# A change to a kernel

A Trainium2 kernel in raw Bass. Each change is traced through the code before it is run; then its result is given, and at the end why.

## The inputs

From the reference program:

~~~python
kernel_name = 'mk_vit_tower_cls_d2_tok_img1024_r4_a6e81d'
~~~

The reference program's inputs, by name, type and shape:

~~~text
x: float32 [64, 3, 84, 84]
cls_tok: float32 [1, 1, 256]
L0_tok_pixel_masks: float32 [4, 1, 168, 168]
L0_tok_conv_w: float32 [256, 3, 14, 14]
L0_tok_class_emb: float32 [256]
L0_tok_la_ln_q_g: float32 [256]
L0_tok_la_ln_q_b: float32 [256]
L0_tok_la_wq: float32 [256, 256]
L0_tok_la_ln_kv_g: float32 [256]
L0_tok_la_ln_kv_b: float32 [256]
L0_tok_la_wkv: float32 [256, 512]
L0_tok_la_proj_w: float32 [256, 256]
L0_tok_la_proj_b: float32 [256]
L0_tok_ga_ln_q_g: float32 [256]
L0_tok_ga_ln_q_b: float32 [256]
L0_tok_ga_wq: float32 [256, 256]
L0_tok_ga_ln_kv_g: float32 [256]
L0_tok_ga_ln_kv_b: float32 [256]
L0_tok_ga_wkv: float32 [256, 512]
L0_tok_ga_proj_w: float32 [256, 256]
L0_tok_ga_proj_b: float32 [256]
L0_tok_mod_w: float32 [256, 256]
L0_tok_mod_b: float32 [256]
L0_attn_W_in: float32 [512, 256]
L0_attn_b_in: float32 [512]
L0_attn_W_s: float32 [256, 256]
L0_attn_b_s: float32 [256]
L0_attn_W_o: float32 [256, 256]
L0_attn_b_o: float32 [256]
L0_ffn_weight: float32 [256, 256]
L1_attn_basis_w: float32 [64, 256]
L1_attn_core: float32 [64, 64]
L1_attn_head_residual: float32 [16, 64, 64]
L1_attn_v_w: float32 [256, 256]
L1_attn_v_b: float32 [256]
L1_attn_o_w: float32 [256, 256]
L1_attn_o_b: float32 [256]
L1_ffn_gate_w: float32 [8, 256]
L1_ffn_ln_gamma: float32 [256]
L1_ffn_ln_beta: float32 [256]
L1_ffn_fc1s: float32 [8, 1024, 256]
L1_ffn_b1s: float32 [8, 1024]
L1_ffn_fc2s: float32 [8, 256, 1024]
L1_ffn_b2s: float32 [8, 256]
~~~

## The kernel

This version passes the check below. Parts that the changes do not touch are left out, as marked.

~~~python
from contextlib import ExitStack
import numpy as np
import concourse.bass as bass
from concourse import mybir
F32 = mybir.dt.float32
ALU = mybir.AluOpType
ACT = mybir.ActivationFunctionType
AX = mybir.AxisListType
P = 128
C = 256
KC = C // P
IMAGES, PATCH, SIDE, CS = 64, 14, 6, 3
# ... lines 13 to 91 left out
def build(nc, x_d, convw_d, cols_d, cons_d, tokw_d, layw_d, exp_d, b1_d, b2_d, out):
    ctx = ExitStack()
    with ctx:
# ... lines 95 to 98 left out
        bank = [ctx.enter_context(nc.psum_tensor(f"bank{i}", [P, 512], F32)) for i in range(8)]
# ... lines 100 to 246 left out
        S = {}
# ... lines 248 to 343 left out
        def _(pe):
            mm = pe.matmul
            def keep_warm(b, n):
                for _ in range(n):
                    mm(bank[b][:, 0:C], zeros[:, 0:P], zeros[:, :], start=True, stop=True)
# ... lines 349 to 471 left out
                    pe.wait_ge(s("qk_dve"), 4)
                    pe.wait_ge(s("qk_act"), 4)
                for m in range(KC):
                    for k in range(KC):
                        for g in range(4):
                            hh = 4 * m + g
                            i = mm(tail_0[w][g * DH:(g + 1) * DH, m * P:(m + 1) * P],
                                   tw["wv"][:, k, hh * DH:(hh + 1) * DH], ctxT[:, k, w * P:(w + 1) * P, hh],
                                   start=(k == 0), stop=(k == KC - 1))
                i.then_inc(s("tail_pe"), 1)
            def project(to, w_, src, w, width):
                for m in range(KC):
                    for k in range(KC):
                        i = mm(to[:, m * width:(m + 1) * width], w_[:, k, m * P:(m + 1) * P],
                               src[:, k, w * width:(w + 1) * width], start=(k == 0), stop=(k == KC - 1))
                i.then_inc(s("tail_pe"), 1)
            def local_proj(w):
                pe.wait_ge(s("tail_dve"), tail_dve("aggT", w))
                project(tail_1[w], tw["proj"], aggT, w, P)
            def local_major(w):
                pe.wait_ge(s("tail_dve"), tail_dve("local", w))
                for k in range(KC):
                    i = pe.transpose(tail_2[w][:, k * P:(k + 1) * P], localT[:, k, w * P:(w + 1) * P], ident)
                i.then_inc(s("tail_pe"), 1)
                project(tail_0[w], tw["mod"], localT, w, P)
            def local_back(w):
                pe.wait_ge(s("tail_dve"), tail_dve("lox", w))
                for k in range(KC):
                    i = pe.transpose(tail_2[w][:, k * P:(k + 1) * P], lox[:, w, k * P:(k + 1) * P], ident)
                i.then_inc(s("tail_pe"), 1)
            def global_scores(w):
                pe.wait_ge(s("lnlT_ready"), KC * (w + 1))
                for k in range(KC):
                    i = mm(tail_1[w][0:H8, 0:P], c_qk[:, k, :], lnlT[:, k, w * P:(w + 1) * P],
                           start=(k == 0), stop=(k == KC - 1))
                i.then_inc(s("tail_pe"), 1)
            def global_values(w):
                pe.wait_ge(s("h0T_act"), KC * (w + 1))
                project(tail_0[w], tw["gwv"], lnlT, w, P)
            def global_spread(w):
                pe.wait_ge(s("tail_dve"), tail_dve("gattn", w))
                for m in range(KC):
                    i = mm(tail_1[w][:, m * P:(m + 1) * P], heads8[:, m, :],
                           gattn[:, 2, w * P:(w + 1) * P], start=True, stop=True)
                i.then_inc(s("tail_pe"), 1)
            def global_proj(w):
                pe.wait_ge(s("tail_dve"), tail_dve("gagg", w))
                project(tail_1[w], tw["gproj"], gaggT, w, GI)
            def ternary_mean():
                pe.wait_ge(s("w_abs_ready"), 1)
                pe.wait_ge(s("h0_ready"), 1)
                mm(bank[0][:, 0:1], mean_m, w_abs, start=True, stop=True).then_inc(s("w_mean_done"), 1)
            h0T_v = h0T[:, :, :, :].rearrange("p k i t -> p k (i t)")
            def tokens_major(g):
                pe.wait_ge(s("cls_set"), KC)
                pe.wait_ge(s("h0T_act"), KC * (g + 1))
                pe.wait_ge(s("tail_dve"), tail_dve("class", g))
                for u in range(TG):
                    for k in range(KC):
                        a = g * GT + u * TR
                        i = pe.transpose(bank[4 * g][0:TR, u * C + k * P:u * C + (k + 1) * P],
                                         h0T_v[:, k, a:a + TR], ident)
                i.then_inc(s("h0_major"), 1)
            def turn_x(n, g):
                pe.wait_ge(s(f"xn_ready{g}"), TG * (n + 1))
                for u in range(TG):
                    for k in range(KC):
                        i = pe.transpose(bank[4 * g + 1][:, k * GT + u * TR:k * GT + (u + 1) * TR],
                                         xn[0:TR, TG * g + u, k * P:(k + 1) * P], ident[0:TR, 0:TR])
                i.then_inc(s(f"x_turned{g}"), 1)
            def channels(b, at, w, cols_, src, done=None):
                for k in range(KC):
                    i = mm(bank[b][:, at:at + GT], w[:, k, cols_:cols_ + P], src[:, k, :],
                           start=(k == 0), stop=(k == KC - 1))
                if done:
                    i.then_inc(s(done), 1)
            def tokens(b, srcT, w, done):
                for u in range(TG):
                    for k in range(KC):
                        i = mm(bank[b][0:TR, u * C:(u + 1) * C], srcT[:, k, u * TR:(u + 1) * TR], w[:, k, :],
# ... lines 552 to 562 stand in the diff
                pe.wait_ge(s("val_ready"), KC * (g + 1))
                for m in range(KC):
                    channels(4 * g, m * GT, lw["w_s"], m * P, val[g], "sv_mm")
            def mix(g):
                pe.wait_ge(s("scan_ready"), g + 1)
                tokens(4 * g + 1, scanT[g], lw["w_o"], "mix_done")
            def ternary(g):
                pe.wait_ge(s(f"xT_ready{g}"), 2)
                pe.wait_ge(s("tern_ready"), 1)
                tokens(4 * g + 2, xT[:, g], lw["tern"], "tern_done")
            def latent_and_v(g):
                pe.wait_ge(s(f"xT_ready{g}"), 3)
                channels(4 * g + 3, 0, lw["basis"], 0, xT[:, g], "lat_done")
                for m in range(KC):
                    channels(4 * g + 2, m * GT, lw["v_w"], m * P, xT[:, g], "v_done")
            def head_products(g):
                pe.wait_ge(s("heads_ready"), 4)
                pe.wait_ge(s("lat_ready"), 2 * (g + 1))
                for i in range(NP2):
                    j, p = i // 2 + NP2 // 2 * (i % 2), i % 2
                    rows = slice(p * R, (p + 1) * R)
                    if j == NP2 - 2:
                        pe.wait_ge(s("vT_ready"), 2 * (g + 1))
                    mm(bank[4 * g + (0, 1, 3, 2)[j // 2]][:, (j % 2) * GT:(j % 2 + 1) * GT],
                       heads[rows, 2 * j:2 * j + 2, :], latD[g][rows, :, p, :], start=True, stop=True)\
                        .then_inc(s("lt_done"), 1)
            def att_scores(g):
                pe.wait_ge(s("lt_act"), 2 * (g + 1))
                pe.wait_ge(s("lt_dve"), 2 * (g + 1))
                for im in range(0, GI, 2):
                    i = mm(bank[4 * g][0:AR, im * 2 * T:(im + 2) * 2 * T],
                           ltT[g][:, im * T:(im + 2) * T, :], latD[g][:, im:im + 2, :, :], start=True, stop=True)
                i.then_inc(s("att_scored"), 1)
            def spread_att(g, t):
                pe.wait_ge(s("att_sum"), 3 * (g + 1))
                if t >= 3:
                    pe.wait_ge(s("y_mul"), T * g + t - 2)
                for b in range(2):
                    to = bank[4 * g + 1 + t % 3][:, 0:KC * GT].rearrange("p (k n) -> p k n", k=KC)
                    to = to[:, :, 0:GI * (t + 1)].rearrange("p k (i b u) -> p k i b u", b=2, u=t + 1)[:, :, :, b, :]
                    i = mm(to, spread[:, b, t, :], att[0][g][:, :, b, :, 0:t + 1].rearrange("q i p u -> q p i u"),
                           start=True, stop=True)
                i.then_inc(s("spread_done"), 1)
            def latent_out(g):
                pe.wait_ge(s("y_ready"), (T - 1) * (g + 1))
                tokens(4 * g, yT[g], lw["o_w"], "lat_out_done")
            def gate_scores(g):
                pe.wait_ge(s(f"xT_ready{g}"), 4)
                for k in range(KC):
                    i = mm(bank[4 * g + 2][0:E8, 0:GT], lw["gate"][:, k, :], xT[:, g, k, :],
                           start=(k == 0), stop=(k == KC - 1))
                i.then_inc(s("gate_done"), 1)
            keep_warm(7, 4)
            conv(0)
            conv(1)
            conv(2)
            conv(3)
            conv(4)
            turn(0)
            conv(5)
            turn(1)
            conv(6)
            turn(2)
            conv(7)
            turn(3)
            window_means(0)
            conv(8)
            class_turned()
            turn(4)
            means_major(0)
            conv(9)
            turn(5)
            conv(10)
            conv(11)
            conv(12)
            turn(6)
            class_query()
            means_back(0)
            conv(13)
            conv(14)
            class_keys()
            turn(7)
            queries(0)
            turn(8)
            project_keys(0)
            turn(9)
            conv(15)
            turn(10)
            conv(16)
            turn(11)
            scores(0)
            conv(17)
            scores(1)
            turn(12)
            conv(18)
            turn(13)
            scores(2)
            turn_att(0)
            window_means(1)
            turn(14)
            attend(0)
            scores(3)
            means_major(1)
            turn(15)
            turn_att(1)
            turn(16)
            scores(4)
            turn(17)
            means_back(1)
            queries(1)
            turn(18)
            turn_att(2)
            attend(1)
            project_keys(1)
            turn_att(3)
            attend(2)
            turn_att(4)
            attend(3)
            scores(5)
            attend(4)
            scores(6)
            values(0)
            scores(7)
            local_proj(0)
            turn_att(5)
            scores(8)
            local_major(0)
            attend(5)
            scores(9)
            turn_att(6)
            local_back(0)
            turn_att(7)
            attend(6)
            global_scores(0)
            global_values(0)
            attend(7)
            turn_att(8)
            global_spread(0)
            turn_att(9)
            attend(8)
            global_proj(0)
            attend(9)
# ... lines 705 to 735 stand in the diff
            keep_warm(3, 1)
            latent_and_v(0)
            mix(1)
            head_products(0)
            keep_warm(7, 2)
            att_scores(0)
            turn_x(1, 1)
            ternary(1)
            keep_warm(7, 2)
            spread_att(0, 0)
            spread_att(0, 1)
            spread_att(0, 2)
            keep_warm(7, 2)
            spread_att(0, 3)
            spread_att(0, 4)
            spread_att(0, 5)
            keep_warm(7, 1)
            turn_x(2, 1)
            keep_warm(7, 1)
            latent_and_v(1)
            head_products(1)
            latent_out(0)
            att_scores(1)
            keep_warm(3, 5)
            turn_x(3, 0)
            keep_warm(3, 1)
            gate_scores(0)
            spread_att(1, 0)
            spread_att(1, 1)
            spread_att(1, 2)
            spread_att(1, 3)
            spread_att(1, 4)
            spread_att(1, 5)
            keep_warm(3, 3)
            latent_out(1)
            keep_warm(3, 7)
            turn_x(3, 1)
            keep_warm(3, 1)
            gate_scores(1)
            pe.wait_ge(s("halved"), G)
            for t in range(UT):
                i = pe.transpose(bank[5][:, t * E8:(t + 1) * E8], val8[:, t * P:(t + 1) * P], ident[0:E8, 0:E8])
            i.then_inc(s("vals_turned"), 1)
            keep_warm(3, 14)
            pe.wait_ge(s("top"), 2 * TOP_ROUNDS)
            for t in range(UT):
                i = pe.transpose(bank[4][:, t * E8:(t + 1) * E8], work8[1][:, t * P:(t + 1) * P],
                                 ident[0:E8, 0:E8])
            i.then_inc(s("marks_turned"), 1)
            pe.wait_ge(s("valT_ready"), 1)
            pe.wait_ge(s("top"), 2 * TOP_ROUNDS + 1)
            rank = bank[5][0:P, 0:UT * E8].rearrange("p (t e) -> p t e", e=E8)
            mm(rank, upto[0:P, 0:P], maskT[0:P, 0:UT, :], start=True, stop=False, skip_group_check=True)
            mm(rank[:, 1, :], every[0:P, 0:P], maskT[0:P, 0, :], start=False, stop=False, skip_group_check=True)
            pe.wait_ge(s("top"), 2 * TOP_ROUNDS + UT - 1)
            mm(rank[:, 2:UT, :], every[0:P, 0:P], maskT[0:P, UT:, :], start=False, stop=True,
               skip_group_check=True).then_inc(s("ranked"), 1)
            pe.wait_ge(s("moved"), 16 * MOVES)
            def gather(part):
                for t in range(UT):
                    pe.wait_ge(s("picked"), UT * part + t + 1)
                    for k in range(KC):
                        i = mm(bank[gather_bank[part] + k][:, 0:TOK // 2], xh2u[:, t, k * P:(k + 1) * P],
                               pick[0:P, t, part * HE:(part + 1) * HE, 0:CAP], start=(t == 0), stop=(t == UT - 1))
                i.then_inc(s("gathered"), 1)
            def turn_weights(q):
                if q == 2:
                    pe.wait_ge(s("ysT_dve"), 2)
                    pe.wait_ge(s("ysT_act"), 2)
                for t in range(UT):
                    pe.wait_ge(s("weighted"), UT * (q // 2) + t + 1)
                    i = pe.transpose(bank[4 + q][:, t * P:(t + 1) * P], wpick[0:P, t, 2 * q:2 * q + 2, :],
                                     ident)
                i.then_inc(s("wpick_turned"), 1)
            def hidden(q):
                for side in range(2):
                    e = 2 * q + side
                    if e < 2 * NDESK:
                        pe.wait_ge(s("experts_in"), 16 * 2 * EARLY)
                    else:
# ... lines 816 to 876 left out
        def _(dve):
# ... lines 878 to 1003 left out
            def local_stats(w):
                dve.wait_ge(s("tail_pe"), tail_pe("lo_major", w))
                dve.bn_stats(l_st[:, w, 0:6], tail_2[w][:, 0:C]).then_inc(s("bn2_done"), 1)
                dve.wait_ge(s("bn2_done"), 2 + w + 1)
                dve.bn_aggr(l_mv[:, w, :], l_st[:, w, :]).then_inc(s("win_mv_ready"), 1)
            def local_norm(w):
                dve.wait_ge(s("win_rs_ready"), 2 + w + 1)
                ts(lox[:, w, :], tail_2[w][:, 0:C], l_mv[:, w, 0:1], l_rs[:, w:w + 1],
                   ALU.subtract, ALU.mult).then_inc(s("tail_dve"), 1)
# ... lines 1013 to 1026 left out
            def global_mix(w):
                sl = slice(w * P, (w + 1) * P)
                dve.wait_ge(s("tail_pe"), tail_pe("gspread", w))
                dve.wait_ge(s("gvT_ready"), w + 1)
                tt(gprod[:, :, sl], tail_1[w][:, 0:C].rearrange("p (k w) -> p k w", k=KC),
                   gvT[:, :, sl], ALU.mult).then_inc(s("g_chain"), 1)
                dve.wait_ge(s("g_chain"), 4 * w + 4)
                dve.tensor_reduce(gaggT[:, :, w * GI:(w + 1) * GI],
                                  gprod[:, :, sl].rearrange("p k (i w) -> p k i w", w=HW), AX.X, ALU.add)\
                    .then_inc(s("tail_dve"), 1)
            def class_out(w):
                dve.wait_ge(s("tail_pe"), tail_pe("gproj", w))
                for m in range(KC):
                    i = ts(h0T[:, m, w * GI:(w + 1) * GI, T - 1], tail_1[w][:, m * GI:(m + 1) * GI],
                           col("gproj_b", m), col("class_emb", m), ALU.add, ALU.add)
                i.then_inc(s("tail_dve"), 1)
# ... lines 1043 to 1054 left out
            def ternary_weight():
                tmp, tmp2 = tern_tmp
                dve.wait_ge(s("w_chain"), 3)
                ts(tmp, flat, w_scale[:, 2:3], w_scale[:, 0:1], ALU.is_lt, ALU.mult).then_inc(s("w_chain"), 1)
                ts(tmp2, flat, w_scale[:, 1:2], w_scale[:, 0:1], ALU.is_gt, ALU.mult).then_inc(s("w_chain"), 1)
                dve.wait_ge(s("w_chain"), 5)
                tt(flat, tmp2, tmp, ALU.subtract).then_inc(s("tern_ready"), 1)
            def norm_stats(n, g, src=None):
                src = h if src is None else src
                if n == 4:
                    dve.wait_ge(s("shift_ready"), G + g + 1)
                if n == 0:
                    dve.wait_ge(s("h0_ready"), g + 1)
                for u in range(TG):
                    dve.bn_stats(t_st[0:TR, TG * g + u, 0:6], src[0:TR, TG * g + u, :]).then_inc(s(f"t_bn{g}"), 1)
                for u in range(TG):
                    dve.wait_ge(s(f"t_bn{g}"), TG * n + u + 1)
                    dve.bn_aggr(t_mv[0:TR, TG * g + u, :], t_st[0:TR, TG * g + u, :]).then_inc(s(f"t_mv_ready{g}"), 1)
            def norm(n, g, src=None, dst=None):
                src, dst = (h if src is None else src), (xn if dst is None else dst)
                dve.wait_ge(s(f"t_rs_ready{g}"), n + 1)
                if 1 <= n < 4:
                    dve.wait_ge(s(f"x_turned{g}"), n)
                for u in range(TG):
                    t = TG * g + u
                    ts(dst[0:TR, t, :], src[0:TR, t, :], t_mv[0:TR, t, 0:1], t_rs[0:TR, t:t + 1],
                       ALU.subtract, ALU.mult).then_inc(s(f"xn_ready{g}"), 1)
# ... lines 1082 to 1087 left out
            def val_out(g):
                for m in range(KC):
                    dve.wait_ge(s("val_mm"), KC * (g + 1))
                    ts(val[g][:, m, :], bank[4 * g + 3][:, m * GT:(m + 1) * GT], col("b_in", KC + m), None, ALU.add)\
                        .then_inc(s("val_ready"), 1)
# ... lines 1093 to 1100 left out
            def scan(g):
                dve.wait_ge(s("sv_tanh"), KC * (g + 1))
                dve.wait_ge(s("gate_made"), g + 1)
                tt(f(sv[g]), f(sv[g]), f(gate_v[g]), ALU.mult).then_inc(s("drive_made"), 1)
                dve.wait_ge(s("drive_made"), g + 1)
                dve.wait_ge(s("keep_made"), 2 * g + 2)
                dve.tensor_tensor_scan(f(scanT[g]), f(keep[g]), f(sv[g]), 0.0, ALU.mult, ALU.add)\
                    .then_inc(s("scan_ready"), 1)
            def add_gated(g):
# ... lines 1110 to 1112 left out
                norm_stats(1, g)
            def add_ternary(g):
                add_to_h(g, 4 * g + 2, h, "tern_done", g + 1)
                dve.wait_ge(s(f"h_ready{g}"), 2)
                norm_stats(2, g)
# ... lines 1118 to 1168 left out
            def add_mixed(g):
# ... lines 1170 to 1172 left out
                norm_stats(3, g)
# ... lines 1174 to 1177 left out
            def twice_normed(g):
                dve.wait_ge(s(f"xn_ready{g}"), 4 * TG)
                norm_stats(4, g, xn)
# ... lines 1181 to 1245 left out
            norm_tile(11)
            stats(13)
            keys_out(0, 0)
            keys_out(0, 1)
            stats(14)
            aggregate(13)
            norm_tile(12)
            class_keys_out()
            norm_tile(13)
            stats(15)
            aggregate(14)
            aggregate(15)
            stats(16)
            ternary_size()
            norm_tile(14)
            masked(0)
            stats(17)
            aggregate(16)
            norm_tile(15)
            masked(1)
            recip(0)
            norm_tile(16)
            recip(1)
            attT(0)
            stats(18)
            aggregate(17)
            masked(2)
            aggregate(18)
            means_out(1)
            norm_tile(17)
            recip(2)
            ctx0(0)
            means_stats(1)
            masked(3)
            means_norm(1)
            masked(4)
            means_affine(1)
            norm_tile(18)
            attT(1)
            queries_apart(1)
            attT(2)
            recip(3)
            recip(4)
            ctx0(1)
            keys_out(1, 0)
            attT(3)
            ctx0(2)
            keys_out(1, 1)
            ctx0(3)
            attT(4)
            masked(5)
            ctx0(4)
            masked(6)
            recip(5)
            agg_out(0)
            masked(7)
            local_out(0)
            attT(5)
            local_stats(0)
            masked(8)
            ctx0(5)
            recip(6)
            recip(7)
            local_norm(0)
            attT(6)
            recip(8)
            masked(9)
            ctx0(6)
            attT(7)
            global_shift(0)
            recip(9)
            ctx0(7)
            global_norm(0)
            attT(8)
            global_mix(0)
            attT(9)
            ctx0(8)
            class_out(0)
            ctx0(9)
            norm_stats(0, 0)
# ... lines 1326 to 1351 stand in the diff
            norm(1, 1)
            att_shift(0)
            att_norm(0)
            add_ternary(1)
            weigh(0, 0)
            weigh(0, 1)
            sum_keys(0, 1)
            weigh(0, 2)
            norm(2, 1)
            weigh(0, 3)
            sum_keys(0, 2)
            weigh(0, 4)
            weigh(0, 5)
            latents_out(1)
            sum_keys(0, 3)
            sum_keys(0, 4)
            sum_keys(0, 5)
            heads_out(1)
            add_mixed(0)
            att_shift(1)
            norm(3, 0)
            att_norm(1)
            twice_normed(0)
            weigh(1, 0)
            weigh(1, 1)
            weigh(1, 2)
            weigh(1, 3)
            sum_keys(1, 1)
            sum_keys(1, 2)
            sum_keys(1, 3)
            weigh(1, 4)
            weigh(1, 5)
            sum_keys(1, 4)
            sum_keys(1, 5)
            halve(0)
            add_mixed(1)
            norm(3, 1)
            twice_normed(1)
            halve(1)
            src = val8
            for r in range(TOP_ROUNDS):
                dve.wait_ge(s("top" if r else "halved"), 2 * r if r else G)
                dve.max(m8[:, r, :], src).then_inc(s("top"), 1)
                dve.wait_ge(s("top"), 2 * r + 1)
                dst = work8[r % 2]
                dve.match_replace(dst, m8[:, r, :], src, -1.0).then_inc(s("top"), 1)
                src = dst
            assert src is work8[1]
            marks = lambda b: b[0:P, 0:UT * E8].rearrange("p (t e) -> p t e", e=E8)
            dve.wait_ge(s("marks_turned"), 1)
            ts(maskT[0:P, 0:UT], marks(bank[4]), 0.0, None, ALU.is_lt).then_inc(s("top"), 1)
            for t in range(2, UT):
                dve.wait_ge(s("top"), 2 * TOP_ROUNDS + t - 1)
                tt(maskT[0:P, UT + t - 2, :], maskT[0:P, (0 if t == 2 else UT + t - 3), :], maskT[0:P, t - 1, :],
                   ALU.add).then_inc(s("top"), 1)
            dve.wait_ge(s("ranked"), 1)
            tt(slotT[0:P], marks(bank[5]), maskT[0:P, 0:UT], ALU.mult).then_inc(s("top"), 1)
            dve.wait_ge(s("top"), 2 * TOP_ROUNDS + UT)
            for part in range(2):
                for t in range(UT):
                    e = slice(part * HE, (part + 1) * HE)
                    tt(pick[0:P, t, e, :], slotT[0:P, t, e].unsqueeze(2).to_broadcast([P, HE, SW]),
                       slots[0:P].unsqueeze(1).to_broadcast([P, HE, SW]), ALU.is_equal).then_inc(s("picked"), 1)
            dve.wait_ge(s("cleared"), 3)
            for part in range(2):
                dve.wait_ge(s("gathered"), part + 1)
                ts(ysT[:, 0, part * HE:(part + 1) * HE, 0:CAP],
                   bank[gather_bank[part]][:, 0:TOK // 2].rearrange("p (e c) -> p e c", e=HE), col("ln_g", 0),
                   col("ln_b", 0), ALU.mult, ALU.add).then_inc(s("ysT_dve"), 1)
            def bias(q):
                for c in range(2):
                    dve.wait_ge(s("hid_done"), 2 * q + c + 1)
                    dve.wait_ge(s(f"b1_in{q % 2}"), 32 * (q // 2 + 1))
                    if q >= 2:
                        dve.wait_ge(s("hid_turned"), 2 * (q - 2) + c + 1)
                    tt(hid[q % 2][:, c * 512:(c + 1) * 512], bank[c][:, :], b1_rows[:, q % 2, c * 512:(c + 1) * 512],
                       ALU.add).then_inc(s("hid_biased"), 1)
            def turned(q):
                dve.wait_ge(s("hid_turned"), 2 * q + 1)
                if q >= 2:
# ... lines 1432 to 1456 left out
        def _(act):
# ... lines 1458 to 1490 left out
            def mod_out(w):
                act.wait_ge(s("tail_pe"), tail_pe("mod", w))
                for m in range(KC):
                    ac(h0T[:, m, w * GI:(w + 1) * GI, 1:1 + HW],
                       tail_0[w][:, m * P:(m + 1) * P].rearrange("p (i w) -> p i w", w=HW),
                       ACT.Identity, bias=col("mod_b", m)).then_inc(s("h0T_act"), 1)
            def keys_in(w):
                act.wait_ge(s("tail_pe"), tail_pe("lox", w))
                for k in range(KC):
                    ac(lnlT[:, k, w * P:(w + 1) * P], tail_2[w][:, k * P:(k + 1) * P], ACT.Identity,
                       bias=col("gkv_b", k), scale=col("gkv_g", k)).then_inc(s("lnlT_ready"), 1)
# ... lines 1502 to 1509 left out
            def tokens_out(g):
                act.wait_ge(s("h0_major"), g + 1)
                ac(h[0:TR, TG * g:TG * (g + 1), :], bank[4 * g][0:TR, :].rearrange("p (u c) -> p u c", u=TG), ACT.Copy)\
                    .then_inc(s("h0_ready"), 1)
# ... lines 1514 to 1523 left out
            def states_out(g):
                for m in range(KC):
                    act.wait_ge(s("sv_mm"), KC * (g + 1))
                    ac(sv[g][:, m, :], bank[4 * g][:, m * GT:(m + 1) * GT], ACT.Tanh, bias=col("b_s", m))\
                        .then_inc(s("sv_tanh"), 1)
            def with_norm(i, g):
                act.wait_ge(s("up_ready"), G * i + g + 1)
                act.wait_ge(s("shift_ready"), G * i + g + 1)
                if i:
                    act.wait_ge(s(f"h_ready{g}"), 3)
                for u in range(TG):
                    t = TG * g + u
                    n = ac(base[0:TR, t, :], h[0:TR, t, :], ACT.Identity, bias=t_dn[0:TR, t:t + 1],
                           scale=t_up[0:TR, t:t + 1])
                n.then_inc(s("base_ready"), 1)
# ... lines 1539 to 1543 left out
            def heads_out(g):
                for n in range(2):
                    act.wait_ge(s("lt_done"), NP2 * g + (7, 8)[n])
                    b = 4 * g + (1, 2)[n]
                    ac(ltT[g][:, :, 4 * n + 2:4 * n + 4].rearrange("p n j -> p j n"),
                       bank[b][:, 0:2 * GT].rearrange("p (j n) -> p j n", j=2), ACT.Copy).then_inc(s("lt_act"), 1)
            def att_exp(g):
                act.wait_ge(s("att_chain"), 3 * (g + 1))
                a1 = att[1][g].rearrange("q i b p t -> q (i b p t)")
                ac(a1, a1, ACT.Exp, scale=R ** -0.5).then_inc(s("att_exp"), 1)
            def gate_out(g):
                act.wait_ge(s("gate_done"), g + 1)
                ac(work8[0][:, g * GT:(g + 1) * GT], bank[4 * g + 2][0:E8, 0:GT], ACT.Tanh)\
                    .then_inc(s("gate_tanh2"), 1)
            groups = range(G)
            copy_pe(0)
            copy_pe(1)
            copy_pe(2)
            copy_pe(3)
            affine(0)
            copy_pe(4)
            copy_pe(5)
            affine(1)
            affine(2)
            copy_pe(6)
            affine(3)
            copy_pe(7)
            copy_pe(8)
            affine(4)
            copy_pe(9)
            affine(5)
            copy_pe(10)
            copy_pe(11)
            affine(6)
            copy_pe(12)
            affine(7)
            copy_pe(13)
            affine(8)
            copy_pe(14)
            keys_out(0, 0)
            affine(9)
            keys_out(0, 1)
            affine(10)
            copy_pe(15)
            copy_pe(16)
            affine(11)
            copy_pe(17)
            expo(0)
            affine(12)
            expo(1)
            copy_pe(18)
            affine(13)
            expo(2)
            affine(14)
            ctx1(0)
            affine(15)
            affine(16)
            expo(3)
            affine(17)
            expo(4)
            affine(18)
            ctx1(1)
            keys_out(1, 0)
            ctx1(2)
            keys_out(1, 1)
            ctx1(3)
            ctx1(4)
            expo(5)
            expo(6)
            expo(7)
            mod_out(0)
            ctx1(5)
            expo(8)
            keys_in(0)
            ctx1(6)
            expo(9)
            global_exp(0)
            values_out(0)
            ctx1(7)
            ctx1(8)
# ... lines 1624 to 1638 stand in the diff
            xT_out(2, 0)
            with_norm(0, 1)
            v_out(0)
            heads_out(0)
            xT_out(1, 1)
            att_exp(0)
            xT_out(2, 1)
            v_out(1)
            heads_out(1)
            att_exp(1)
            xT_out(3, 0)
            with_norm(1, 0)
            gate_out(0)
            xT_out(3, 1)
            gate_out(1)
            with_norm(1, 1)
            act.wait_ge(s("vals_turned"), 1)
            ac(valT, bank[5][:, 0:UT * E8].rearrange("p (t e) -> p t e", e=E8), ACT.Copy)\
                .then_inc(s("valT_ready"), 1)
            act.wait_ge(s("cleared"), 3)
            for part in range(2):
                act.wait_ge(s("gathered"), part + 1)
                ac(ysT[:, 1, part * HE:(part + 1) * HE, 0:CAP],
                   bank[gather_bank[part] + 1][:, 0:TOK // 2].rearrange("p (e c) -> p e c", e=HE), ACT.Identity,
                   bias=col("ln_b", 1), scale=col("ln_g", 1)).then_inc(s("ysT_act"), 1)
            def gelu(q):
                for c in range(2):
                    act.wait_ge(s("hid_biased"), 2 * q + c + 1)
                    hc = hid[q % 2][:, c * 512:(c + 1) * 512]
                    ac(hc, hc, ACT.Gelu_apprx_tanh).then_inc(s("hid_ready"), 1)
            gelu(0)
            for q in range(E8 // 2):
                if q + 1 < E8 // 2:
                    gelu(q + 1)
                act.wait_ge(s("hid_turned"), 2 * q + 2)
                if q >= 2:
                    act.wait_ge(s("eo_done"), q - 1)
                ac(hidT[q % 2][:, 4:8, :].rearrange("p f n -> p (f n)"), bank[3][:, :], ACT.Copy)\
                    .then_inc(s("hidT_act"), 1)
        @block.gpsimd
        def _(pool):
            pool.memset(zeros[:, :], 0.0).then_inc(s("constants_set"), 1)
            pool.memset(half, -0.5).then_inc(s("constants_set"), 1)
            pool.memset(eps, EPS).then_inc(s("constants_set"), 1)
            pool.wait_ge(s("constants_set"), 3)
            def rsqrt(var, rs, name, parts=P):
                pool.tensor_tensor(rs, var, half[0:parts, 0:rs.shape[1]], ALU.pow).then_inc(s(name), 1)
            def rs_tile(t):
                j = t % RING
                pool.wait_ge(s("mv_ready"), t + 1)
                if t >= RING:
                    pool.wait_ge(s("xhat_ready"), t - (RING - 1))
                pool.tensor_tensor(a_rs[j][0:TP], a_mv[j][0:TP, 1:2], half[0:TP, 0:1], ALU.pow).then_inc(s("rs_ready"), 1)
            def keep_xhat(t):
                j = t % RING
                pool.wait_ge(s("xhat_ready"), t + 1)
                pool.tensor_copy(xhat_all[0:TP, t, :], xhat[j][0:TP]).then_inc(s("xall_done"), 1)
            core = w_of(layw, LAYW, "core")
            coreT = w_of(layw, LAYW, "coreT")
            n_head = 0
            def head_step(i):
                nonlocal n_head
                n_head += 1
                i.then_inc(s("head_steps"), 1)
                pool.wait_ge(s("head_steps"), n_head)
            def prepare_heads(t):
                if t == 3:
                    pool.wait_ge(s("heads_in"), 16)
                    head_step(pool.tensor_tensor(core, core, coreT, ALU.add))
                    head_step(pool.tensor_scalar(core, core, 0.5 / NH, None, ALU.mult))
                if t in (4, 5):
                    a = 4 * (t - 4)
                    head_step(pool.tensor_tensor(tree[:, a:a + 4, :], heads[:, a:a + 4, :], heads[:, a + 8:a + 12, :], ALU.add))
                if t in (6, 7, 8):
                    n = (4, 2, 1)[t - 6]
                    head_step(pool.tensor_tensor(tree[:, 0:n, :], tree[:, 0:n, :], tree[:, n:2 * n, :], ALU.add))
                if t == 8:
                    head_step(pool.tensor_scalar(tree[:, 0, :], tree[:, 0, :], 1.0 / NH, None, ALU.mult))
                    head_step(pool.tensor_tensor(core, core, tree[:, 0, :], ALU.subtract))
                if 9 <= t < 13:
# ... lines 1719 to 1956 left out
~~~

## The check

Each version is built for the chip and then run in the instruction-level simulator with its race detector on. The run must end, and the outputs must be finite and agree with the reference within bounds. A version can fail by a data race, a semaphore race, a deadlock, NaN or inf, wrong values, a read of memory that it has not written, or a refusal by the build. The simulator fills memory that was never written with NaN and refuses most reads of bytes that still belong to an earlier tile.

## Change 1, to the kernel above

~~~diff
--- before.py
+++ after.py
@@ -552,11 +552,12 @@
                                start=(k == 0), stop=(k == KC - 1))
                 i.then_inc(s(done), 1)
             groups = range(G)
-            def val_and_gate(g):
+            def val_in(g):
                 pe.wait_ge(s(f"xT_ready{g}"), 1)
                 pe.wait_ge(s("layw_in"), 16)
                 for m in range(KC):
                     channels(4 * g + 3, m * GT, lw["w_in"], C + m * P, xT[:, g], "val_mm")
+            def gate_in(g):
                 for m in range(KC):
                     channels(4 * g + 2, m * GT, lw["w_in"], m * P, xT[:, g], "gate_mm")
             def states(g):
@@ -705,31 +706,27 @@
             pe.wait_ge(s("masked"), 2 * STEPS)
             tokens_major(0)
             values(1)
-            keep_warm(4, 1)
             local_proj(1)
-            keep_warm(4, 2)
             turn_x(0, 0)
+            local_major(1)
+            val_in(0)
+            local_back(1)
+            gate_in(0)
             ternary_mean()
-            val_and_gate(0)
-            local_major(1)
-            keep_warm(4, 3)
-            states(0)
-            local_back(1)
-            keep_warm(4, 2)
             global_scores(1)
             global_values(1)
+            states(0)
+            global_spread(1)
+            global_proj(1)
             mix(0)
-            global_spread(1)
-            keep_warm(4, 4)
-            global_proj(1)
             keep_warm(4, 2)
+            tokens_major(1)
             turn_x(1, 0)
-            tokens_major(1)
+            turn_x(0, 1)
             pe.wait_ge(s("val_ready"), KC)
+            val_in(1)
+            gate_in(1)
             ternary(0)
-            keep_warm(3, 5)
-            turn_x(0, 1)
-            val_and_gate(1)
             states(1)
             pe.wait_ge(s("val_ready"), KC * G)
             turn_x(2, 0)
@@ -1326,26 +1323,26 @@
             agg_out(1)
             norm(0, 0)
             local_out(1)
+            local_stats(1)
+            local_norm(1)
+            val_out(0)
             ternary_scale()
-            ternary_weight()
-            local_stats(1)
-            val_out(0)
-            local_norm(1)
             gates_out(0)
-            scan(0)
             global_shift(1)
             global_norm(1)
+            scan(0)
+            global_mix(1)
+            class_out(1)
+            ternary_weight()
             add_gated(0)
-            global_mix(1)
+            norm_stats(0, 1)
             norm(1, 0)
-            class_out(1)
-            norm_stats(0, 1)
-            add_ternary(0)
             norm(0, 1)
-            norm(2, 0)
             val_out(1)
             gates_out(1)
             scan(1)
+            add_ternary(0)
+            norm(2, 0)
             latents_out(0)
             add_gated(1)
             heads_out(0)
@@ -1624,15 +1621,15 @@
             ctx1(9)
             tokens_out(0)
             xT_out(0, 0)
+            mod_out(1)
+            keys_in(1)
             gates(0)
-            mod_out(1)
-            states_out(0)
-            keys_in(1)
-            with_norm(0, 0)
             global_exp(1)
             values_out(1)
+            states_out(0)
+            with_norm(0, 0)
+            tokens_out(1)
             xT_out(1, 0)
-            tokens_out(1)
             xT_out(0, 1)
             gates(1)
             states_out(1)
~~~

### Trace

1. Hunks in order.
   - PE definitions: `val_and_gate(g)` splits into `val_in(g)` (bank 4g+3, `val_mm`) and `gate_in(g)` (bank 4g+2, `gate_mm`, with no wait of its own).
   - PE order: several `keep_warm(4, …)` calls go. `local_major(1)` and `local_back(1)` move up. `ternary_mean()` (bank 0 column 0, `w_mean_done`) moves behind `gate_in(0)`. `states(0)` (bank 0) moves behind `global_values(1)`, and `mix(0)` behind `global_proj(1)`. `tokens_major(1)` and `turn_x(0, 1)` move ahead, and group 1's value and gate products move before `ternary(0)`.
   - DVE order: `local_stats(1)`, `local_norm(1)` and `val_out(0)` move before `ternary_scale()`. `ternary_weight()` moves behind `class_out(1)`, `scan(0)` behind `global_norm(1)`, and `add_ternary(0)` behind `scan(1)`.
   - ACT order: `mod_out(1)` and `keys_in(1)` move before `gates(0)`, `states_out(0)` behind `values_out(1)`, and `tokens_out(1)` before `xT_out(1, 0)`.

2. Does `gate_in` lose a guard? `val_in(g)` keeps `xT_ready{g} >= 1` and the `layw_in` wait. Both calls `gate_in(0)` and `gate_in(1)` come later on the same PE queue than the matching `val_in`, so the waits cover them. `gate_mm` and `val_mm` still rise by KC per group, group 0 first.

3. Do the counted tail semaphores keep their sequence? For window 1, the PE increments `tail_pe` in the order values, local_proj, local_major (two increments, transposes then `mod`), local_back, global_scores, global_values, global_spread, global_proj. The old list gives the same order, as only other work was interleaved. On the DVE the tail calls run agg_out, local_out, local_stats, local_norm, global_shift, global_norm, global_mix, class_out, again the old relative order. `lnlT_ready` and `h0T_act` come from `keys_in(1)` and `mod_out(1)`, whose mutual order is also unchanged. The numbers from `tail_pe(...)` and `tail_dve(...)` keep their meaning.

4. Is there a cycle of waits?
   - `local_back(1)` needs `local_norm(1)`, which needs `local_stats(1)` and `win_rs_ready`. `local_stats(1)` needs `local_major(1)`, already issued.
   - `val_out(0)` needs `val_mm` 2, from `val_in(0)`, ahead of `local_back(1)`.
   - `ternary_mean` needs `h0_ready` 1, from `tokens_out(0)`.
   - `keys_in(1)` needs `local_back(1)`, and `global_scores(1)` needs `lnlT_ready` 4.
   - `states(0)` needs `val_ready` 2, and `scan(0)` needs `sv_tanh` from `states_out(0)`, which follows `values_out(1)`.
   - `global_mix(1)` follows `scan(0)`, `global_proj(1)` follows `gagg`, and `mix(0)` needs `scan_ready` 1.
   - `tokens_major(1)` needs `class_out(1)`, `tokens_out(1)` gives `h0_ready` 2, and `norm_stats(0, 1)` waits for it after `add_gated(0)`.
   
   No cycle appears in the printed lines. GpSimd's order in this stretch is left out, but the relative order of the `norm_stats` calls is unchanged: (1,0), (0,1), (2,0).

5. Bank 0, traced through its users.
   - `tokens_major(0)` writes `bank[0][0:TR, …]`, and `tokens_out(0)` reads it and raises `h0_ready`.
   - `ternary_mean` waits `h0_ready` 1, then runs `mm(bank[0][:, 0:1], mean_m, w_abs, …).then_inc(s("w_mean_done"), 1)`. That orders it after the read.
   - `states(0)` runs `channels(4 * g, m * GT, lw["w_s"], …)`, which for g=0, m=0 writes `bank[0][:, 0:GT]`. Column 0 is among those, so the mean is overwritten.

6. Who reads the mean, and is that read done before `states(0)`? The body of `ternary_scale` is left out. The mean exists only in PSUM bank 0. GpSimd and DMA cannot reach PSUM under the Trainium skill's PSUM page, so the reader is ACT or DVE. No ACT call in the hunk handles the ternary weight. On the DVE, `ternary_weight` waits `w_chain` 3 and consumes `w_scale`, and `ternary_scale()` is the call that stands before it in the DVE list. The read of `bank[0][:, 0:1]` therefore belongs to `ternary_scale()`.

7. What ordered the two before? The old DVE list was `ternary_scale()`, `ternary_weight()`, `local_stats(1)`, `val_out(0)`. `states(0)` waits `pe.wait_ge(s("val_ready"), KC * (g + 1))`, which is 2, and both increments come from `val_out(0)`. The DVE is a strict FIFO, and `val_out(0)` stood behind the reader, so `val_ready` 2 implied that the mean had been read.

8. What orders them now? The DVE list is `local_norm(1)`, `val_out(0)`, `ternary_scale()`, so `val_ready` reaches 2 before `ternary_scale()` begins. The PE waits between `ternary_mean()` and the first matmul of `states(0)` are these:
   - `lnlT_ready` 4, from `keys_in(1)`, which waits `tail_pe` lox, hence `local_norm(1)`. That is ahead of `ternary_scale()` on the DVE.
   - `h0T_act` 4, from `mod_out(1)`, which waits only `tail_pe` mod and the earlier ACT calls.
   - `val_ready` 2, from `val_out(0)`, also ahead of the reader.
   
   `global_exp(1)`, which would depend on the later `global_shift(1)`, sits behind `keys_in(1)` on ACT and is not waited for before `states(0)`. No printed wait places the read before the write.

9. Could luck in timing close this? `ternary_scale()` can start once `w_mean_done` is 1, while the PE runs `global_scores(1)` and `global_values(1)`, so the read probably lands first. That is only timing. The PSUM page warns that a TensorE write and a VectorE read on one bank and quadrant must be semaphore-guarded. A race detector judges the missing order itself. If the DVE were late, the scale would be computed from state products.

10. Remaining places, briefly.
    - `ternary(0)` waits `tern_ready` and `xT_ready0` 2. The latter follows `gates(0)` on ACT, so bank 2's gate products are already read.
    - `turn_x(1, 0)` waits for `norm(1, 0)`, behind `add_gated(0)` on the DVE, so bank 1's `mix(0)` output has been consumed.
    - `states(1)` writes bank 4 after `val_ready` 4. `val_in(1)` waited `xT_ready1`, whose ACT producer follows `tokens_out(1)`, so that bank is drained.
    - `keep_warm(4, 2)` precedes `tokens_major(1)` in PE order.
    
    These close.

11. Weighing: counts and waits look live and operands are unchanged. One ordering was lost: moving `val_out(0)` ahead of `ternary_scale()` removes the only edge between the mean's reader and `states(0)` on bank 0. The forecast is a data race on `bank[0]` column 0, between the DVE read in `ternary_scale()` and the PE write in `states(0)`. The residual doubt is the unprinted body of `ternary_scale`.

Verdict before the run: it fails with a data race (chance of passing: 8 in 100).

### Result

The version failed with a data race.

~~~text
PsumBankConflict: PSUM bank conflict (core 0): DVE READ(bank0) and the earlier PE WRITE(bank0) both use PSUM bank 0, partitions 0-31, and nothing orders them: the earlier instruction is PE instruction #410 and engine DVE is only synchronized with PE instructions through #400.
Prior Instruction I-776 :  PE Matmult out=[dt.float32@bank0_set+192:[[512, 128], [1, 192]]] in=[dt.float32@bench_set+4800:[[12700, 128], [1, 192]], dt.float32@layw_set+2560:[[5520, 128], [1, 128]]] start_tensor_calc=False stop_tensor_calc=True tile_size=(128, 128) tile_position=(0, 0)  update:S[sv_mm]++1
Current Instruction I-1752 : DVE TensorScalarPtr wait:S[w_mean_done]>=1 out=[dt.float32@small_set+558:[[940, 128], [1, 1]]] in=[dt.float32@bank0_set:[[512, 128], [1, 1]], 0.00001] op0=AluOpType.max reverse0=False op1=AluOpType.bypass reverse1=False apply_transpose=False is_tensor_scalar_addr=False is_scalar_tensor_tensor=False is_tensor_tensor_scan=False negate_second_output=False  update:S[w_chain]++1
~~~

## Trying a fix

Steps 6 to 8 found it. The DVE read of `bank0` waiting `w_mean_done` is ordered only through PE #400; PE #410, with `sv_mm`, is the second output of `states(0)`, at +192. The repair must make `val_ready` 2 imply that read again.

~~~diff
--- before.py
+++ after.py
@@ -1326,6 +1326,6 @@
             local_stats(1)
             local_norm(1)
+            ternary_scale()
             val_out(0)
-            ternary_scale()
             gates_out(0)
             global_shift(1)
~~~

`states(0)` waits for both increments of `val_out(0)`, which now follow the mean's read on the in-order DVE. `ternary_mean()` needs only `local_norm(1)` and earlier work, so the swap closes no visible cycle. Counts stay unchanged. A later fault may still hide in the left-out GpSimd order, since `norm_stats(2, 0)` now follows `scan(1)`; the unchanged rest otherwise looks sound. Chance of passing: 84 in 100.

The patched version passed the check.

The pass confirms that the swap cures the race: `val_out(0)` raises `val_ready` only after `ternary_scale()`, without a new wait. The left-out GpSimd order feared in the forecast blocked nothing; a chip run was not made. "The repair must make `val_ready` 2 imply that read again" is too strict: `states(0)` could wait on the read's own `w_chain` increment. Only the early place of `val_out(0)` is given up.

## Why change 1 failed

The PSUM page gives the rule: a TensorE write beside a VectorE access in one bank and quadrant raises `PSUM_COLLISION`, so a semaphore has to order them. Before the change the place of `ternary_scale()` ahead of `val_out(0)` on the DVE gave that order through `val_ready`. A late read would take state products. A chip run could be harmed (not run).

The trace in hindsight. The forecast was right. Steps 7 and 8 decided it, and both hold.

Step 9's guess that the read probably lands first was not borne out: the message calls the PE write the earlier one and the DVE read the current instruction.

Step 6 placed the read in `ternary_scale()` without its body. The message settles the engine, bank, column and `w_mean_done` wait, and the pass after moving that call supports the placement. The pair reported is the m=1 matmul; the column 0 overlap that the trace named belongs to the m=0 matmuls.

Step 10 named no second fault, though parts of it, such as the body of `gates(0)`, rest on left-out lines. The patched version passed with those parts unchanged.

To carry over. When calls are reordered on an engine whose FIFO order carried a PSUM bank release, check for every reader of the bank that at least one wait ahead of the bank's next writer still implies that the read is done. The increment that meets such a wait may be the read's own, one on a compute instruction or a drain that stands behind the read on the same engine, or one that follows the read through other waits. A later call's semaphore may have been the only cover for an earlier read.
